# Re-measured cost figures for the list planner, and a different spacer ahead of the Pool queue's indirect scatters, in a two-layer macaron kernel

A Trainium2 kernel in Tile, reviewed for correctness before it was run.

## The reference

~~~python
import numpy as np
import jax
import jax.numpy as jnp
def _softmax(x, axis=-1):
    return jax.nn.softmax(x, axis=axis)
def _gelu(x):
    return jax.nn.gelu(x, approximate=True)
def _silu(x):
    return jax.nn.silu(x)
def _sigmoid(x):
    return jax.nn.sigmoid(x)
def _layernorm(x, axis=-1, eps=1e-05):
    m = jnp.mean(x, axis=axis, keepdims=True)
    v = jnp.var(x, axis=axis, keepdims=True)
    return (x - m) / jnp.sqrt(v + eps)
def _scatter_add(tgt, idx, src, axis=0):
    return tgt.at[idx].add(src)
def _segment_sum(src, seg, n):
    return jax.ops.segment_sum(src, seg, n)
kernel_name = 'mk_macaron_d2_jaxref_r8_38b5b1'
def setup_inputs(seed: int=0):
    np.random.seed(seed)
    _w = jnp.asarray
    def _L0_attn_setup():
        import jax, jax.numpy as jnp
        import numpy as np
        D_MODEL = 128
        NUM_HEADS = 16
        HEAD_DIM = D_MODEL // NUM_HEADS
        key = jax.random.key(seed)
        ks = jax.random.split(key, 5)
        B, S = (1, 512)
        scale = 0.02
        return {'x': jax.random.normal(ks[0], (B, S, D_MODEL), dtype=jnp.float32), 'w_q': jax.random.normal(ks[1], (D_MODEL, D_MODEL), dtype=jnp.float32) * scale, 'w_k': jax.random.normal(ks[2], (D_MODEL, D_MODEL), dtype=jnp.float32) * scale, 'w_v': jax.random.normal(ks[3], (D_MODEL, D_MODEL), dtype=jnp.float32) * scale, 'w_o': jax.random.normal(ks[4], (D_MODEL, D_MODEL), dtype=jnp.float32) * scale}
    _L0_attn_in = _L0_attn_setup()
    def _L0_ffn_setup():
        import jax, jax.numpy as jnp
        import numpy as np
        EPS = float(jnp.finfo(jnp.float32).eps)
        TOP_K = 2
        def rmsnorm(x, w):
            return x * jax.lax.rsqrt(jnp.mean(x * x, axis=-1, keepdims=True) + EPS) * w
        B, T, D_IN, D_MODEL, D_FF, D_OUT, E = (8, 128, 128, 128, 512, 128, 8)
        STD = 0.02
        key = jax.random.key(seed)
        ks = jax.random.split(key, 8)
        return {'s': jax.random.normal(ks[0], (B, T, D_IN), dtype=jnp.float32), 'W_in': STD * jax.random.normal(ks[1], (D_MODEL, D_IN), dtype=jnp.float32), 'in_norm_w': jnp.ones((D_MODEL,), dtype=jnp.float32), 'Wr': STD * jax.random.normal(ks[2], (E, D_MODEL), dtype=jnp.float32), 'expert_bias': jnp.zeros((E,), dtype=jnp.float32), 'Wg': STD * jax.random.normal(ks[3], (E, D_FF, D_MODEL), dtype=jnp.float32), 'Wu': STD * jax.random.normal(ks[4], (E, D_FF, D_MODEL), dtype=jnp.float32), 'Wd': STD * jax.random.normal(ks[5], (E, D_MODEL, D_FF), dtype=jnp.float32), 'enorm_w': jnp.ones((E, D_MODEL), dtype=jnp.float32), 'out_norm_w': jnp.ones((D_MODEL,), dtype=jnp.float32), 'W_out': STD * jax.random.normal(ks[6], (D_OUT, D_MODEL), dtype=jnp.float32)}
    _L0_ffn_in = _L0_ffn_setup()
    def _L1_attn_setup():
        import jax, jax.numpy as jnp
        import numpy as np
        EMBED_DIM = 128
        D1 = 128
        FEAT = 32
        RPE_LAYERS = 3
        LOWER = 0.99
        LN_EPS = 1e-05
        def _layernorm(h, g, b):
            mu = jnp.mean(h, axis=-1, keepdims=True)
            var = jnp.mean((h - mu) ** 2, axis=-1, keepdims=True)
            return (h - mu) * jax.lax.rsqrt(var + LN_EPS) * g + b
        key = jax.random.key(seed)
        ks = jax.random.split(key, 9)
        s = lambda k, sh: jax.random.normal(k, sh, jnp.float32) * 0.02
        return {'x': jax.random.normal(ks[0], (4, 512, EMBED_DIM), jnp.float32), 'W_uv': s(ks[1], (EMBED_DIM, 2 * D1)), 'W_o': s(ks[2], (D1, EMBED_DIM)), 'rpe_in_w': s(ks[3], (1, FEAT)), 'rpe_hid_w': s(ks[4], (RPE_LAYERS, FEAT, FEAT)), 'rpe_ln_g': jnp.ones((RPE_LAYERS, FEAT), jnp.float32), 'rpe_ln_b': jnp.zeros((RPE_LAYERS, FEAT), jnp.float32), 'rpe_out_w': s(ks[5], (FEAT, D1)), 'decay_gamma': s(ks[6], (D1,))}
    _L1_attn_in = _L1_attn_setup()
    def _L1_ffn_setup():
        import jax, jax.numpy as jnp
        import numpy as np
        DIM = 128
        def _reference_tuple_inner(x, W_r, W_k, W_v, mu_r, mu_k):
            B, T, C = x.shape
            x_prev = jnp.concatenate([jnp.zeros((B, 1, C), x.dtype), x[:, :-1, :]], axis=1)
            xr = mu_r * x + (1.0 - mu_r) * x_prev
            xk = mu_k * x + (1.0 - mu_k) * x_prev
            r = jax.nn.sigmoid(jnp.einsum('btc,dc->btd', xr, W_r))
            k = jnp.einsum('btc,dc->btd', xk, W_k)
            k_act = jnp.square(jax.nn.relu(k))
            out = r * jnp.einsum('btc,dc->btd', k_act, W_v)
            new_state = x[:, -1, :]
            return (out, new_state)
        key = jax.random.key(seed)
        ks = jax.random.split(key, 6)
        B, T, C = (8, 256, DIM)
        x = jax.random.normal(ks[0], (B, T, C), dtype=jnp.float32)
        s = 1.0 / np.sqrt(C)
        W_r = jax.random.uniform(ks[1], (C, C), jnp.float32, -s, s)
        W_k = jax.random.uniform(ks[2], (C, C), jnp.float32, -s, s)
        W_v = jax.random.uniform(ks[3], (C, C), jnp.float32, -s, s)
        mu_r = jax.random.uniform(ks[4], (C,), jnp.float32)
        mu_k = jax.random.uniform(ks[5], (C,), jnp.float32)
        return {'x': x, 'W_r': W_r, 'W_k': W_k, 'W_v': W_v, 'mu_r': mu_r, 'mu_k': mu_k}
    _L1_ffn_in = _L1_ffn_setup()
    _d = {'L0_attn_x': _L0_attn_in['x'], 'L0_attn_w_q': _L0_attn_in['w_q'], 'L0_attn_w_k': _L0_attn_in['w_k'], 'L0_attn_w_v': _L0_attn_in['w_v'], 'L0_attn_w_o': _L0_attn_in['w_o'], 'L0_ffn_W_in': _L0_ffn_in['W_in'], 'L0_ffn_in_norm_w': _L0_ffn_in['in_norm_w'], 'L0_ffn_Wr': _L0_ffn_in['Wr'], 'L0_ffn_expert_bias': _L0_ffn_in['expert_bias'], 'L0_ffn_Wg': _L0_ffn_in['Wg'], 'L0_ffn_Wu': _L0_ffn_in['Wu'], 'L0_ffn_Wd': _L0_ffn_in['Wd'], 'L0_ffn_enorm_w': _L0_ffn_in['enorm_w'], 'L0_ffn_out_norm_w': _L0_ffn_in['out_norm_w'], 'L0_ffn_W_out': _L0_ffn_in['W_out'], 'L1_attn_W_uv': _L1_attn_in['W_uv'], 'L1_attn_W_o': _L1_attn_in['W_o'], 'L1_attn_rpe_in_w': _L1_attn_in['rpe_in_w'], 'L1_attn_rpe_hid_w': _L1_attn_in['rpe_hid_w'], 'L1_attn_rpe_ln_g': _L1_attn_in['rpe_ln_g'], 'L1_attn_rpe_ln_b': _L1_attn_in['rpe_ln_b'], 'L1_attn_rpe_out_w': _L1_attn_in['rpe_out_w'], 'L1_attn_decay_gamma': _L1_attn_in['decay_gamma'], 'L1_ffn_W_r': _L1_ffn_in['W_r'], 'L1_ffn_W_k': _L1_ffn_in['W_k'], 'L1_ffn_W_v': _L1_ffn_in['W_v'], 'L1_ffn_mu_r': _L1_ffn_in['mu_r'], 'L1_ffn_mu_k': _L1_ffn_in['mu_k']}
    _x0 = _d['L0_attn_x']
    _d['L0_attn_x'] = jax.random.normal(jax.random.fold_in(jax.random.key(seed), 1), (8, 256, 128), dtype=_x0.dtype)
    del _x0
    return _d
def reference(L0_attn_x, L0_attn_w_q, L0_attn_w_k, L0_attn_w_v, L0_attn_w_o, L0_ffn_W_in, L0_ffn_in_norm_w, L0_ffn_Wr, L0_ffn_expert_bias, L0_ffn_Wg, L0_ffn_Wu, L0_ffn_Wd, L0_ffn_enorm_w, L0_ffn_out_norm_w, L0_ffn_W_out, L1_attn_W_uv, L1_attn_W_o, L1_attn_rpe_in_w, L1_attn_rpe_hid_w, L1_attn_rpe_ln_g, L1_attn_rpe_ln_b, L1_attn_rpe_out_w, L1_attn_decay_gamma, L1_ffn_W_r, L1_ffn_W_k, L1_ffn_W_v, L1_ffn_mu_r, L1_ffn_mu_k):
    def _L0_attn_ref(x, w_q, w_k, w_v, w_o):
        import jax, jax.numpy as jnp
        import numpy as np
        D_MODEL = 128
        NUM_HEADS = 16
        HEAD_DIM = D_MODEL // NUM_HEADS
        B, S, _ = x.shape
        q = x @ w_q.T
        k = x @ w_k.T
        v = x @ w_v.T
        q = q.reshape(B, S, NUM_HEADS, HEAD_DIM)
        k = k.reshape(B, S, NUM_HEADS, HEAD_DIM)
        v = v.reshape(B, S, NUM_HEADS, HEAD_DIM)
        scale = HEAD_DIM ** (-0.5)
        scores = jnp.einsum('bqhd,bkhd->bhqk', q, k) * scale
        weights = jax.nn.softmax(scores, axis=-1)
        out = jnp.einsum('bhqk,bkhd->bqhd', weights, v)
        concat = out.reshape(B, S, D_MODEL)
        return concat @ w_o.T
    def _L0_ffn_ref(s, W_in, in_norm_w, Wr, expert_bias, Wg, Wu, Wd, enorm_w, out_norm_w, W_out):
        import jax, jax.numpy as jnp
        import numpy as np
        EPS = float(jnp.finfo(jnp.float32).eps)
        TOP_K = 2
        def rmsnorm(x, w):
            return x * jax.lax.rsqrt(jnp.mean(x * x, axis=-1, keepdims=True) + EPS) * w
        B, T, _ = s.shape
        x = s.reshape(B * T, -1)
        h = rmsnorm(x @ W_in.T, in_norm_w)
        logits = h @ Wr.T
        _, idx = jax.lax.top_k(logits + expert_bias, TOP_K)
        sel = jnp.take_along_axis(logits, idx, axis=-1)
        g_topk = jax.nn.softmax(sel, axis=-1)
        N = logits.shape[0]
        gates = jnp.zeros_like(logits).at[jnp.arange(N)[:, None], idx].set(g_topk)
        out = jnp.zeros_like(h)
        for e in range(Wg.shape[0]):
            gate = jax.nn.silu(h @ Wg[e].T)
            up = h @ Wu[e].T
            oe = rmsnorm(gate * up @ Wd[e].T, enorm_w[e])
            out = out + gates[:, e:e + 1] * oe
        s_hat = rmsnorm(out, out_norm_w) @ W_out.T
        return s_hat.reshape(B, T, -1)
    def _L1_attn_ref(x, W_uv, W_o, rpe_in_w, rpe_hid_w, rpe_ln_g, rpe_ln_b, rpe_out_w, decay_gamma):
        import jax, jax.numpy as jnp
        import numpy as np
        EMBED_DIM = 128
        D1 = 128
        FEAT = 32
        RPE_LAYERS = 3
        LOWER = 0.99
        LN_EPS = 1e-05
        def _layernorm(h, g, b):
            mu = jnp.mean(h, axis=-1, keepdims=True)
            var = jnp.mean((h - mu) ** 2, axis=-1, keepdims=True)
            return (h - mu) * jax.lax.rsqrt(var + LN_EPS) * g + b
        b, n, d = x.shape
        act = jax.nn.silu
        uv = act(x @ W_uv)
        u, v = jnp.split(uv, 2, axis=-1)
        idx = jnp.arange(n, dtype=x.dtype)[:, None]
        h = act(idx @ rpe_in_w)
        for i in range(RPE_LAYERS):
            h = act(_layernorm(h, rpe_ln_g[i], rpe_ln_b[i]) @ rpe_hid_w[i])
        t = h @ rpe_out_w
        gamma = LOWER + (1.0 - LOWER) * jax.nn.sigmoid(decay_gamma)
        t = t * jnp.exp(jnp.arange(n, dtype=x.dtype)[:, None] * jnp.log(gamma)[None, :])
        L = 2 * n
        tf = jnp.fft.rfft(t, n=L, axis=0)
        vf = jnp.fft.rfft(v, n=L, axis=1)
        o = jnp.fft.irfft(tf[None] * vf, n=L, axis=1)[:, :n, :]
        return u * o @ W_o
    def _L1_ffn_ref(x, W_r, W_k, W_v, mu_r, mu_k):
        import jax, jax.numpy as jnp
        import numpy as np
        DIM = 128
        def _reference_tuple_inner(x, W_r, W_k, W_v, mu_r, mu_k):
            B, T, C = x.shape
            x_prev = jnp.concatenate([jnp.zeros((B, 1, C), x.dtype), x[:, :-1, :]], axis=1)
            xr = mu_r * x + (1.0 - mu_r) * x_prev
            xk = mu_k * x + (1.0 - mu_k) * x_prev
            r = jax.nn.sigmoid(jnp.einsum('btc,dc->btd', xr, W_r))
            k = jnp.einsum('btc,dc->btd', xk, W_k)
            k_act = jnp.square(jax.nn.relu(k))
            out = r * jnp.einsum('btc,dc->btd', k_act, W_v)
            new_state = x[:, -1, :]
            return (out, new_state)
        return _reference_tuple_inner(x, W_r, W_k, W_v, mu_r, mu_k)[0]
    x = L0_attn_x
    x = x + 0.5 * _L0_ffn_ref(_layernorm(x, axis=-1), L0_ffn_W_in, L0_ffn_in_norm_w, L0_ffn_Wr, L0_ffn_expert_bias, L0_ffn_Wg, L0_ffn_Wu, L0_ffn_Wd, L0_ffn_enorm_w, L0_ffn_out_norm_w, L0_ffn_W_out)
    x = x + _L0_attn_ref(_layernorm(x, axis=-1), L0_attn_w_q, L0_attn_w_k, L0_attn_w_v, L0_attn_w_o)
    x = x + 0.5 * _L0_ffn_ref(_layernorm(x, axis=-1), L0_ffn_W_in, L0_ffn_in_norm_w, L0_ffn_Wr, L0_ffn_expert_bias, L0_ffn_Wg, L0_ffn_Wu, L0_ffn_Wd, L0_ffn_enorm_w, L0_ffn_out_norm_w, L0_ffn_W_out)
    x = x + 0.5 * _L1_ffn_ref(_layernorm(x, axis=-1), L1_ffn_W_r, L1_ffn_W_k, L1_ffn_W_v, L1_ffn_mu_r, L1_ffn_mu_k)
    x = x + _L1_attn_ref(_layernorm(x, axis=-1), L1_attn_W_uv, L1_attn_W_o, L1_attn_rpe_in_w, L1_attn_rpe_hid_w, L1_attn_rpe_ln_g, L1_attn_rpe_ln_b, L1_attn_rpe_out_w, L1_attn_decay_gamma)
    x = x + 0.5 * _L1_ffn_ref(_layernorm(x, axis=-1), L1_ffn_W_r, L1_ffn_W_k, L1_ffn_W_v, L1_ffn_mu_r, L1_ffn_mu_k)
    return x
_drawn_inputs = setup_inputs
def setup_inputs(seed=0):
    import zlib
    import numpy as np
    out = dict(_drawn_inputs(seed))
    spreads = {'L0_ffn_in_norm_w': (1.0, 0.2),
     'L0_ffn_expert_bias': (0.0, 0.1),
     'L0_ffn_enorm_w': (1.0, 0.2),
     'L0_ffn_out_norm_w': (1.0, 0.2),
     'L1_attn_rpe_ln_g': (1.0, 0.6),
     'L1_attn_rpe_ln_b': (0.0, 0.8)}
    factors = {'L0_attn_w_q': 8.0,
     'L0_attn_w_k': 8.0,
     'L0_attn_w_v': 8.0,
     'L0_attn_w_o': 8.0,
     'L1_attn_W_uv': 8.0,
     'L1_attn_W_o': 8.0,
     'L1_attn_rpe_in_w': 8.0,
     'L1_attn_rpe_hid_w': 8.0,
     'L1_attn_rpe_out_w': 8.0,
     'L1_attn_decay_gamma': 8.0,
     'L1_ffn_W_r': 9.323,
     'L1_ffn_mu_r': 26.783,
     'L1_ffn_mu_k': 3.241}
    for name, (base, spread) in spreads.items():
        noise = np.random.default_rng([zlib.crc32(name.encode()), seed]).standard_normal(out[name].shape)
        drawn = base * np.exp(spread * noise) if base else spread * noise
        out[name] = jnp.asarray(drawn.astype(out[name].dtype))
    for name, factor in factors.items():
        out[name] = (out[name] * factor).astype(out[name].dtype)
    return out
~~~

## The kernel before

This version passed the check below.

Parts that the change does not touch are left out, as marked.

~~~python
from contextlib import ExitStack
import concourse.bass as bass
import concourse.tile as tile
from concourse import mybir
from concourse.bass import ts
from concourse.masks import make_identity
from concourse._compat import with_exitstack
F32 = mybir.dt.float32
I32 = mybir.dt.int32
AF = mybir.ActivationFunctionType
ALU = mybir.AluOpType
AX = mybir.AxisListType
PSUM = bass.MemoryType.PSUM
P = 128
B, S, D = 8, 256, 128
NTOK = B * S
TILES = NTOK // P
H, HD = 16, 8
E, DFF = 8, 512
NFC = DFF // P
FEAT, LAYERS = 32, 3
RMS_EPS = 1.1920928955078125e-07
LN_EPS = 1e-05
GAMMA_LOW = 0.99
BIG = 1e30
ROW = D + 1
WALL = 3 * DFF + D
FILL = 8
FAR = 1 << 20
REGION = NTOK + P
DUMMY = E * REGION + 1
HS_ROWS = DUMMY + P
SEG = 3 * E
NSLOT = (2 * NTOK + E * (P - 1)) // P
NFULL = -(-(NTOK - E * (P - 1)) // P)
NHALF = (NTOK + E * (P - 1)) // P
# ... lines 37 to 46 left out
TINY = 0.17
class Buf:
    def __init__(self, kind):
        self.kind, self.ap = kind, None
    def v(self, n, pattern=None, **sizes):
        ap = self.ap[:, 0:n]
        return ap.rearrange(pattern, **sizes) if pattern else ap
class Op:
    pass
class Plan:
    LAG, SLACK, SWITCH, FLIGHT, RATE = 0.15, 0.1, 1.3, 2.0, 0.25e6
    SLOT, LATE, AHEAD, ROUNDS = 3.0, (-60.0, 0.0), 0.0, 20
    def __init__(self):
        self.ops, self.state, self.bufs = [], {}, {}
    def add(self, engines, run, r=(), w=(), p=(), lag=0.0, table=None, size=0, boost=0.0):
        o = Op()
        o.engines, o.run, o.lag, o.table, o.size, o.boost = engines, run, lag, table, size, boost
        o.n, o.after, o.bufs = len(self.ops), [], []
        for x in (*r, *w, *p):
            if isinstance(x, Buf) and x not in o.bufs:
# ... lines 67 to 80 left out
        o.wait = wait
        o.flight = lag + (self.FLIGHT + size / self.RATE if size else 0.0)
        for b in wait:
            b.after.append(o)
# ... lines 85 to 197 left out
    def reverse(self, done):
# ... lines 199 to 203 left out
        while waiting:
# ... lines 205 to 211 left out
            _, o, e, s = best
            near = [x for x in waiting if was[x][1] == e and max(at[e], ready[x] + x.flight + self.LAG) <= s + self.SLACK]
            o = max(near, key=lambda x: was[x][4])
            s = max(at[e], ready[o] + o.flight + self.LAG)
# ... lines 216 to 231 left out
BANKS = 8
WIDE = {"pair": 2, "bank": 1}
KINDS = {
# ... lines 235 to 248 left out
def macaron_kernel(ctx: ExitStack, tc: tile.TileContext, a: dict, out: bass.AP):
    nc = tc.nc
    const = ctx.enter_context(tc.tile_pool(name="const", bufs=1))
    work = ctx.enter_context(tc.tile_pool(name="work", bufs=1))
    psum = ctx.enter_context(tc.tile_pool(name="psum", bufs=1, space=PSUM))
    banks = psum.tile([P, BANKS, 512], F32, tag="banks", name="banks")
    plan = Plan()
    eng = {"DVE": nc.vector, "POOL": nc.gpsimd, "ACT": nc.scalar}
    def fixed(name, shape, dt=F32):
        return const.tile(shape, dt, tag=name, name=name)
    def dve(cost, run, **k):
        return plan.add({"DVE": cost}, lambda e: run(), **k)
    def act(cost, run, **k):
        return plan.add({"ACT": cost}, lambda e: run(), **k)
    def pool(cost, run, **k):
        return plan.add({"POOL": cost}, lambda e: run(), **k)
    def pe(cost, run, **k):
        return plan.add({"PE": cost}, lambda e: run(), lag=0.12, **k)
    def dma(nbytes, run, issue=0.42, **k):
        return plan.add({"SP": issue}, lambda e: run(), size=nbytes, **k)
    def bc_last(ap, n):
        return ap.unsqueeze(len(ap.shape)).to_broadcast([*ap.shape, n])
    def sm():
        return Buf("sm")
    def load(name, shape, src=None, split=None):
        t = fixed(name, shape)
        n = 4 * P
        for x in shape[1:]:
            n *= x
        dma(n, lambda: nc.sync.dma_start(t, a[name] if src is None else src), w=[name])
        return t
    def load_col(name):
        return load(name, [P, 1], a[name].rearrange("(p o) -> p o", o=1))
    x_src = a["x"].rearrange("b (i p) c -> p (b i) c", p=P)
    out_dst = out.rearrange("b (i p) c -> p (b i) c", p=P)
    xs = fixed("xs", [P, TILES, D])
    def X(t, n=1):
        return [("x", i) for i in range(t, t + n)]
    def load_x(c):
        dma(4 * P * P * 4, lambda: nc.sync.dma_start(xs[:, ts(c, 4), :], x_src[:, ts(c, 4), :]), w=X(4 * c, 4))
    ident = fixed("ident", [P, P])
    pool(2.0, lambda: make_identity(nc, ident), w=["ident"])
    mhalf = fixed("mhalf", [P, 1])
    pool(0.3, lambda: nc.gpsimd.memset(mhalf, -0.5), w=["mhalf"])
    load_x(0)
    win = load("win", [P, D])
    inw = load_col("inw")
    wr_t = load("wr_t", [P, E])
    eb = load("eb", [P, E], a["eb"].partition_broadcast(P))
    tabc = load("tabc", [P, TABC])
    tri = load("tri", [P, P])
    load_x(1)
    load_x(2)
    load_x(3)
    tokid = fixed("tokid", [P, TILES, 2], I32)
    dma(P * 128, lambda: nc.sync.dma_start(tokid, a["tokid"]), w=["tokid"])
    ones = fixed("ones", [P, P])
    pool(0.5, lambda: nc.gpsimd.memset(ones, 1.0), w=["ones"])
    hole = fixed("hole", [P, FILL, ROW])
    def make_hole():
        nc.gpsimd.memset(hole, 0.0)
        nc.gpsimd.memset(hole[:, :, D].bitcast(I32), FAR)
    pool(3.0, make_hole, w=["hole"])
    cut = {"o": 0}
    def piece(n):
        cut["o"] += n
        return tabc[:, cut["o"] - n : cut["o"]]
    order, base, mine = piece(E), piece(E), piece(E)
    who24, reg24 = piece(SEG), piece(SEG)
    tcol, far_t, near_t, behind = piece(1), piece(1), piece(1), piece(1)
    rpe_in = load("rpe_in", [P, FEAT], a["rpe_in"].partition_broadcast(P))
    rpe_g = load("rpe_g", [P, LAYERS, FEAT], a["rpe_g"].partition_broadcast(P))
    rpe_b = load("rpe_b", [P, LAYERS, FEAT], a["rpe_b"].partition_broadcast(P))
    rpe_hid = fixed("rpe_hid", [FEAT, LAYERS, FEAT])
    dma(12288, lambda: nc.sync.dma_start(rpe_hid, a["rpe_hid"].rearrange("l i o -> i l o")), w=["rpe_hid"])
    rpe_out = fixed("rpe_out", [FEAT, D])
    dma(16384, lambda: nc.sync.dma_start(rpe_out, a["rpe_out"]), w=["rpe_out"])
    decay = load("decay", [P, D], a["decay"].partition_broadcast(P))
    csm = load("csm", [P, 3])
    idx_col, onehot = csm[:, 0:2], csm[:, 2:3]
    onw = load_col("onw")
    wout_t = load("wout_t", [P, D])
# ... lines 331 to 334 left out
    w_go = load("w_go", [P, D])
    win_r = fixed("win_r", [P, D + E])
    wmean = fixed("wmean", [P, 1])
    wrn = fixed("wrn", [P, E])
# ... lines 339 to 352 left out
    def fold_mix(name, w, mu):
        new, old = fixed(f"{name}_new", [P, D]), fixed(f"{name}_old", [P, D])
        mixes[name] = (new, old)
        def run():
            nc.vector.tensor_scalar(new, w, mu, None, ALU.mult)
            nc.vector.tensor_sub(old, w, new)
        dve(0.6, run, r=[f"rw_{name}", f"mu_{name}"], w=[f"mix_{name}"])
    def fold_rest():
        dve(
# ... lines 362 to 367 left out
    NQ = 3
    qs = [fixed(f"q{i}", [P, 4, S]) for i in range(NQ)]
    ks = [fixed(f"k{i}", [P, 4, S]) for i in range(NQ)]
    vs = [fixed(f"v{i}", [P, 2, H, 32]) for i in range(NQ)]
    NM = 4
    ms = [fixed(f"m{i}", [P, 2, 4, 32]) for i in range(NM)]
    def fill_lanes():
        def lanes(t):
            nc.gpsimd.memset(t, 0.0)
            nc.gpsimd.memset(t[:, :, :, HD : HD + 1], 1.0)
        ones_row = onehot.unsqueeze(2).to_broadcast([P, 4, S])
        for i in range(NQ):
            pool(1.9, lambda i=i: nc.gpsimd.memset(qs[i], 0.0), r=[("tab", 0, 1)], w=[("q", i)])
            pool(2.5, lambda i=i: nc.gpsimd.tensor_copy(ks[i], ones_row), r=["csm", ("tab", 0, 1)], w=[("k", i)])
            pool(2.5, lambda i=i: lanes(vs[i]), r=[("tab", 0, 1)], w=[("v", i)])
        for i in range(NM):
            pool(0.6, lambda i=i: nc.gpsimd.memset(ms[i], 0.0), r=[("tab", 0, 1)], w=[("m", i)])
    def spread(n, t0):
        bs, st = sm(), sm()
        def one(i):
            nc.vector.bn_stats(bs.v(6 * n, "p (t s) -> p t s", t=n)[:, i, :], xs[:, t0 + i, :])
        for i in range(n):
            dve(0.28, lambda i=i: one(i), r=X(t0 + i), p=[bs])
        def rest():
            b = bs.v(6 * n, "p (t s) -> p t s", t=n)
            v = nc.vector
            s = st.v(3 * n, "p (k t) -> p k t", k=3)
            v.tensor_sub(s[:, 2], b[:, :, 1], b[:, :, 4])
            v.tensor_add(s[:, 0], b[:, :, 2], b[:, :, 5])
            v.tensor_add(s[:, 1], b[:, :, 1], b[:, :, 4])
            v.scalar_tensor_tensor(s[:, 2], s[:, 2], float(D) / 4, s[:, 2], ALU.mult, ALU.mult)
            v.tensor_add(s[:, 0], s[:, 0], s[:, 2])
        dve(5 * TINY, rest, r=[bs], w=[st])
        return st
    def power(buf, n, cost=None):
        pool(
            cost or 0.35 + 0.16 * n,
            lambda: nc.gpsimd.tensor_tensor(buf.v(n), buf.v(n), mhalf.to_broadcast([P, n]), ALU.pow),
            r=["mhalf"],
            w=[buf],
        )
    def flip(src, n, dst_bank):
        for t in range(n):
            nc.tensor.transpose(dst_bank.ap[:, ts(t, P)], src(t), ident)
    def normed_t(n, t0, wide=False):
        st = spread(n, t0)
        mr = sm()
        def scales():
            s = st.v(3 * n, "p (k t) -> p k t", k=3)
            nc.vector.tensor_scalar(mr.v(n), s[:, 0], 1.0 / D, LN_EPS, ALU.mult, ALU.add)
            nc.vector.tensor_scalar(s[:, 1], s[:, 1], 0.5, None, ALU.mult)
        dve(2 * TINY, scales, r=[], w=[st, mr])
        power(mr, n)
        xn = Buf("k2")
        def one(e, i):
            eng[e].tensor_scalar(
                xn.ap[:, ts(i, D)],
                xs[:, t0 + i, :],
                st.ap[:, n + i : n + i + 1],
                mr.ap[:, i : i + 1],
                ALU.subtract,
                ALU.mult,
            )
        for i in range(n):
            plan.add(
                {"POOL": 0.79, "DVE": 0.28},
                lambda e, i=i: one(e, i),
                r=[st, mr, *X(t0 + i)],
                p=[xn],
            )
        pt = Buf("bank")
        pe(turn_(n), lambda: flip(lambda t: xn.ap[:, ts(t, D)], n, pt), r=[xn, "ident"], w=[pt])
        xt = Buf("k2")
        if not wide:
            act(act_(n * P), lambda: nc.scalar.copy(xt.v(n * P), pt.v(n * P)), r=[pt], w=[xt])
            return xt
        m = n // 2
# ... lines 445 to 458 left out
    def begin_layer(f):
        L = layer[f] = {}
# ... lines 461 to 472 left out
    def dispatch(f, t0, n, half):
        L = layer[f]
# ... lines 475 to 500 left out
        dve(
            TINY,
            lambda: nc.vector.tensor_copy(
                ll.v(n * E, "p (i j e) -> p i j e", i=2, j=m), parts()[:, :, :, D:wide]
            ),
            r=[ph],
            w=[ll],
        )
        sq, ss = Buf("k2"), sm()
        def square(t):
            nc.scalar.activation(sq.ap[:, ts(t, D)], h.ap[:, ts(t, D)], AF.Square, accum_out=ss.ap[:, t : t + 1])
        for t in range(n):
            act(act_(D, 0.2), lambda t=t: square(t), r=[h], p=[sq, ss])
        ri = sm()
        dve(
            TINY,
            lambda: nc.vector.scalar_tensor_tensor(ri.v(n), ss.v(n), 1.0 / D, z.v(n), ALU.mult, ALU.add),
            r=[ss, z],
            w=[ri],
        )
        power(ri, n)
        hrow = Buf("row")
        def rows():
            return hrow.v(n * 2 * ROW, "p (t k r) -> p t k r", t=n, k=2)
        plan.add(
            {"POOL": 0.5, "DVE": TINY},
            lambda e: eng[e].tensor_copy(rows()[:, :, :, D].bitcast(I32), tokid[:, t0 : t0 + n, :]),
            r=["tokid", h],
            p=[hrow],
        )
        def scaled(t):
            u = h.ap[:, ts(t, D)].unsqueeze(1).to_broadcast([P, 2, D])
            nc.scalar.activation(rows()[:, t, :, 0:D], u, AF.Copy, scale=ri.ap[:, t : t + 1])
        for t in range(n):
            act(act_(2 * D, 0.09), lambda t=t: scaled(t), r=[h, ri], p=[hrow])
        lg, sel, one, mask = sm(), sm(), Buf("sm"), sm()
        sh, sh2 = [P, n, E], [P, n, 2, E]
        posi = sm()
        gate = sm()
        L["gates"][t0] = (gate, n)
        def choice():
            v = nc.vector
            g = lg.v(n * E, "p (t e) -> p t e", t=n)
            v.tensor_mul(g, ll.v(n * E, "p (t e) -> p t e", t=n), bc_last(ri.v(n), E))
            lb = mask.v(n * E, "p (t e) -> p t e", t=n)
            o2 = one.v(n * 2 * E, "p (t k e) -> p t k e", t=n, k=2)
            v.tensor_add(lb, g, eb.unsqueeze(1).to_broadcast(sh))
            mx = sel.ap[:, 2 * n : 3 * n]
            eq = gate.v(n * E, "p (t e) -> p t e", t=n)
            for k in range(2):
                v.tensor_reduce(mx, lb, AX.X, ALU.max)
                v.tensor_tensor(eq, lb, bc_last(mx, E), ALU.is_equal)
                v.tensor_mul(eq, eq, order.unsqueeze(1).to_broadcast(sh))
                v.tensor_reduce(mx, eq, AX.X, ALU.max)
                v.tensor_tensor(o2[:, :, k, :], eq, bc_last(mx, E), ALU.is_equal)
                if k == 0:
                    v.scalar_tensor_tensor(lb, o2[:, :, 0, :], -BIG, lb, ALU.mult, ALU.add)
            v.tensor_add(lb, o2[:, :, 0, :], o2[:, :, 1, :])
            v.memset(mask.ap[:, n * E : (n + 1) * E], 0.0)
        dve(14 * TINY + 0.2, choice, r=[ll, ri, "eb", "tabc"], w=[lg, sel, one, mask, gate])
        pr = Buf("bank")
        carry = fixed(f"carry{tag}", [P, E])
        before = L["carry"]
        L["carry"] = carry
        name = ("carry", tag)
        prev = L.get("carry_name", "tabc")
        L["carry_name"] = name
        def ranks():
            m = mask.v((n + 1) * E, "p (t e) -> p t e", t=n + 1)
            r = pr.v((n + 1) * E, "p (t e) -> p t e", t=n + 1)
            nc.tensor.matmul(r, tri, m, start=True, stop=False)
# ... lines 572 to 575 left out
            nc.tensor.matmul(
                r, ident, before.unsqueeze(1).to_broadcast([P, n + 1, E]), start=False, stop=True
            )
        pe(mm_(n + 2, 1), ranks, r=[mask, "tri", "ones", "ident", prev], w=[pr])
        def place():
            v = nc.vector
            r = pr.v((n + 1) * E, "p (t e) -> p t e", t=n + 1)
            o2 = one.v(n * 2 * E, "p (t k e) -> p t k e", t=n, k=2)
            v.tensor_copy(carry, r[:, n])
            both = gate.v(n * 2 * E, "p (t k e) -> p t k e", t=n, k=2)
            v.tensor_mul(both, r[:, 0:n].unsqueeze(2).to_broadcast(sh2), o2)
            pos = posi.v(2 * n, "p (t k) -> p t k", t=n)
# ... lines 588 to 590 left out
        def selected():
            v = nc.vector
            o2 = one.v(n * 2 * E, "p (t k e) -> p t k e", t=n, k=2)
            both = gate.v(n * 2 * E, "p (t k e) -> p t k e", t=n, k=2)
            g = lg.v(n * E, "p (t e) -> p t e", t=n)
            v.tensor_mul(both, g.unsqueeze(2).to_broadcast(sh2), o2)
            s = sel.v(2 * n, "p (t k) -> p t k", t=n)
            v.tensor_reduce(s, both, AX.X, ALU.add)
            mx = sel.ap[:, 2 * n : 3 * n]
            v.tensor_reduce(mx, s, AX.X, ALU.max)
            v.tensor_sub(gate.v(2 * n, "p (t k) -> p t k", t=n), s, bc_last(mx, 2))
        dve(4 * TINY + 0.1, selected, r=[lg, one], w=[sel, gate])
        for t in range(n):
            for k in range(2):
                def scatter(t=t, k=k):
                    apart()
                    ins = nc.gpsimd.indirect_dma_start(
                        out=L["hs"],
                        out_offset=bass.IndirectOffsetOnAxis(
                            ap=posi.ap[:, 2 * n + 2 * t + k : 2 * n + 2 * t + k + 1].bitcast(I32), axis=0
                        ),
                        in_=rows()[:, t, k, :],
                        in_offset=None,
                    )
                    alone(ins, [f"hs{f}_{half}"], [f"hs{f}_0", f"hs{f}_1", f"hsr{f}_0"])
                    if not half:
                        L["sent"].append(ins.ins.name)
                pool(0.97, scatter, r=[hrow, posi], p=[("hs", f, half)], lag=2.2, boost=0.0 if half else Plan.AHEAD)
    gap = fixed("gap", [1, 1])
    def apart():
        nc.gpsimd.memset(gap, 0.0)
    def alone(ins, joins, ignores):
        for g in ignores:
            tc.declare_no_dep(ins.ins, group=g, reason="rows of their own")
        for g in joins:
            tc.add_to_no_dep_group(g, ins.ins)
    def gates_exp(f, half, after=()):
        L = layer[f]
        for t0, (gate, n) in L["gates"].items():
            if (t0 >= TILES // 2) != bool(half) or (f, t0) in gates_done:
                continue
            gates_done[f, t0] = g = fixed(f"gates{f}_{t0}", [P, n, 2])
            act(
                act_(2 * n),
                lambda gate=gate, n=n: nc.scalar.activation(gate.v(2 * n), gate.v(2 * n), AF.Exp),
                w=[gate],
                r=list(after),
                table="exp",
            )
            def rest(gate=gate, n=n, g=g):
                v = nc.vector
                mx = gate.ap[:, 2 * n : 3 * n]
                e = gate.v(2 * n, "p (t k) -> p t k", t=n)
                v.tensor_reduce(mx, e, AX.X, ALU.add)
                v.reciprocal(mx, mx)
# ... lines 646 to 648 left out
    def table(f, stage):
        L = layer[f]
# ... lines 651 to 693 left out
        def slots():
# ... lines 695 to 711 left out
            v.tensor_mul(oh.v(segs), oh.v(segs), who24[:, 0:segs])
            v.tensor_reduce(acc[:, 1:2], oh.v(segs), AX.X, ALU.add)
            v.tensor_scalar(acc[:, 2:3], le[:, segs : segs + 1], far_t, near_t, ALU.mult, ALU.add)
            v.tensor_add(tab[:, 0:1], acc[:, 0:1], acc[:, 2:3])
            v.tensor_copy(tab[:, 1:2], acc[:, 1:2])
        dve(13 * TINY, slots, r=[("nblk", f, stage), "tabc"], w=[*bufs, ("tab", f, stage)])
        L["tab"][stage] = tab
        if stage == 0:
            return
        at = sm()
        def ends():
            v = nc.vector
            v.tensor_mul(at.v(E), carry, mine)
            v.tensor_reduce(at.ap[:, E : E + 1], at.v(E), AX.X, ALU.add)
            v.tensor_tensor(at.ap[:, E + 1 : E + 2].bitcast(I32), at.ap[:, E : E + 1], behind, ALU.add)
        dve(3 * TINY, ends, r=["tabc", name], w=[at])
        def fill():
            apart()
            ins = nc.gpsimd.indirect_dma_start(
                out=L["hs"],
                out_offset=bass.IndirectOffsetOnAxis(ap=at.ap[:, E + 1 : E + 2].bitcast(I32), axis=0),
                in_=hole.rearrange("p r w -> p (r w)"),
                in_offset=None,
            )
            alone(ins, [f"hs{f}_1"], [f"hs{f}_0", f"hs{f}_1", f"hsr{f}_0"])
        pool(0.97, fill, r=[at, "hole"], p=[("hs", f, 1)], lag=2.5)
    SP = mybir.EngineType.SP
    behind_data = mybir.DependencyInfo(mybir.DependencyClass.Sync, mybir.DependencyReason.DATA)
    def slot(f, t, silu):
        L = layer[f]
        early = t < NFULL
        stage = 0 if early else 1
        tab = L["tab"][stage]
        hst, w, wd = Buf("hst"), Buf("w"), Buf("wd")
        need = [("hs", f, 0)] if early else [("hs", f, 0), ("hs", f, 1)]
        values = {}
        def registers():
            _, (row, e) = nc.values_load_multi_w_load_instructions(
                tab[t : t + 1, 0:2], engines=[SP], min_val=0, max_val=HS_ROWS - P
            )
            values["row"], values["e"] = row, nc.s_assert_within(e, 0, E - 1)
        def rows():
            ins = nc.sync.dma_start(hst.ap, L["hs"][bass.ds(values["row"], P), :])
            if early:
                alone(ins, [f"hsr{f}_0"], [f"hs{f}_1"])
                for name in L["sent"]:
                    tc.add_manual_dep(ins.ins, name, behind_data, reason="rows of the first half")
        def part(to, lo, hi):
            nc.sync.dma_start(to.ap, a["wall"][bass.ds(values["e"], 1), :, lo:hi].rearrange("o p f -> p (o f)"))
        regs = Buf("regs")
        plan.add({"SP": 0.55}, lambda e: registers(), r=[("tab", f, stage)], w=[regs])
        dma(P * ROW * 4, rows, r=[regs, *need], w=[hst])
        dma(P * 2 * DFF * 4, lambda: part(w, 0, 2 * DFF), r=[regs], w=[w])
        dma(P * (DFF + D) * 4, lambda: part(wd, 2 * DFF, WALL), r=[regs], w=[wd])
        pt, ht = Buf("bank"), Buf("d")
        pe(turn_(1), lambda: nc.tensor.transpose(pt.v(P), hst.ap[:, 0:D], ident), r=[hst, "ident"], w=[pt])
        plan.add(
            {"ACT": act_(P, 0.09), "DVE": dve_(P)},
            lambda e: nc.scalar.activation(ht.ap, pt.v(P), AF.Copy, scale=inw)
            if e == "ACT"
            else nc.vector.tensor_scalar(ht.ap, pt.v(P), inw, None, ALU.mult),
            r=[pt, "inw"],
            w=[ht],
        )
        pair, sg, hg = Buf("pair"), Buf("k2"), Buf("k2")
        def gate_up():
            for half in range(2):
                for k in range(NFC):
                    nc.tensor.matmul(
                        pair.ap[:, half, ts(k, P)],
                        w.ap[:, half * DFF + k * P : half * DFF + k * P + P],
                        ht.ap,
                        start=True,
# ... lines 785 to 787 left out
        if silu:
            act(
                act_(DFF),
                lambda: nc.scalar.activation(sg.v(DFF), pair.ap[:, 0], AF.Silu),
                p=[pair],
# ... lines 793 to 803 left out
        else:
# ... lines 805 to 820 left out
            dve(
                dve_(DFF),
                lambda: nc.vector.scalar_tensor_tensor(
                    hg.v(DFF), sg.v(DFF), 0.5, pair.ap[:, 1], ALU.mult, ALU.mult
                ),
                r=[("u", f, t), sg],
                p=[pair],
                w=[hg],
            )
        py, yrow, sq = Buf("bank"), Buf("yrow"), Buf("d")
        def down():
            for k in range(NFC):
                nc.tensor.matmul(
                    py.v(D),
                    hg.ap[:, ts(k, P)],
                    wd.ap[:, ts(k, D)],
                    start=(k == 0),
                    stop=(k == NFC - 1),
                )
        pe(mm_(4, P), down, r=[hg, wd], w=[py])
        act(
            act_(D, 0.2),
            lambda: nc.scalar.activation(sq.ap, py.v(D), AF.Square, accum_out=yrow.ap[:, D : D + 1]),
            r=[py],
            w=[sq, yrow],
        )
        dve(
            dve_(D),
            lambda: nc.vector.tensor_mul(yrow.ap[:, 0:D], py.v(D), wd.ap[:, DFF : DFF + D]),
            r=[py, wd],
            p=[yrow],
        )
        def scatter():
            apart()
            ins = nc.gpsimd.indirect_dma_start(
                out=L["y2"],
                out_offset=bass.IndirectOffsetOnAxis(ap=hst.ap[:, D : D + 1].bitcast(I32), axis=0),
                in_=yrow.ap,
                in_offset=None,
                bounds_check=2 * NTOK - 1,
                oob_is_err=False,
            )
            late = t >= NHALF
            alone(ins, [f"y{f}_{int(late)}"], [f"y{f}_0", f"y{f}_1", *([f"yr{f}"] if late else [])])
            if not late:
                L["given"].append(ins.ins.name)
        late = t >= NHALF
        turn = (NSLOT if late else NHALF) - 1 - t
        pool(
            0.97,
            scatter,
            r=[hst, yrow],
            p=[("y", f, int(late))],
            lag=2.2,
            boost=Plan.SLOT * turn + (Plan.LATE[f] if late else 0.0),
        )
    def combine(f, t0, n, half):
        L = layer[f]
        y = Buf("row")
        def Y():
            return y.v(2 * n * ROW, "p (k t r) -> p k t r", k=2, t=n)
        for k in range(2):
            def fetch(k=k):
                r = k * NTOK + t0 * P
                ins = nc.sync.dma_start(Y()[:, k], L["y2"][r : r + n * P, :].rearrange("(t p) c -> p t c", p=P))
                if not half:
                    alone(ins, [f"yr{f}"], [f"y{f}_1"])
                    for name in L["given"]:
                        tc.add_manual_dep(ins.ins, name, behind_data, reason="rows of the first half")
            need = [("y", f, 0), ("y", f, 1)] if half else [("y", f, 0)]
            dma(n * P * ROW * 4, fetch, r=need, p=[y])
        cf, acc = sm(), Buf("k2")
        gs = [(g0, gates_done[f, g0], L["gates"][g0][1]) for g0 in L["gates"] if (f, g0) in gates_done]
        g0, g, gn = next(x for x in gs if x[0] <= t0 < x[0] + x[2])
# ... lines 895 to 910 left out
        def part1(t):
            nc.vector.scalar_tensor_tensor(
                acc.ap[:, ts(t, D)],
                Y()[:, 1, t, 0:D],
                cf.ap[:, n + t : n + t + 1],
                acc.ap[:, ts(t, D)],
                ALU.mult,
                ALU.add,
            )
        for t in range(n):
            plan.add(
                {"ACT": act_(D, 0.09), "POOL": 0.79, "DVE": 0.28},
                lambda e, t=t: part0(e, t),
                r=[y, cf],
                p=[acc, ("acc", f, t0, t)],
            )
        for t in range(n):
            dve(0.28, lambda t=t: part1(t), r=[y, cf], p=[acc], w=[("acc", f, t0, t)])
        pt, at = Buf("bank"), Buf("k2")
        pe(turn_(n), lambda: flip(lambda t: acc.ap[:, ts(t, D)], n, pt), r=[acc, "ident"], w=[pt])
        act(act_(n * P), lambda: nc.scalar.copy(at.v(n * P), pt.v(n * P)), r=[pt], w=[at])
        sq, ri = Buf("k2"), sm()
        def square(t):
            nc.scalar.activation(sq.ap[:, ts(t, D)], acc.ap[:, ts(t, D)], AF.Square, accum_out=ri.ap[:, t : t + 1])
        for t in range(n):
            act(act_(D, 0.2), lambda t=t: square(t), r=[acc], p=[sq, ri])
        dve(
            TINY,
            lambda: nc.vector.tensor_scalar(ri.v(n), ri.v(n), 1.0 / D, RMS_EPS, ALU.mult, ALU.add),
            w=[ri],
        )
        power(ri, n)
        pp = Buf("bank")
        def out_():
            for t in range(n):
                nc.tensor.matmul(pp.ap[:, ts(t, D)], at.ap[:, ts(t, P)], wout_o, start=True, stop=True)
        pe(mm_(n, D), out_, r=[at, "wout_o"], w=[pp])
        def add(t):
            x = xs[:, t0 + t, :]
            nc.vector.scalar_tensor_tensor(x, pp.ap[:, ts(t, D)], ri.ap[:, t : t + 1], x, ALU.mult, ALU.add)
        for t in range(n):
            dve(0.28, lambda t=t: add(t), r=[pp, ri], w=X(t0 + t))
    heads = {n: [tc.dram_tile([P, S], F32, name=f"{n}d{i}") for i in range(2)] for n in ("q", "k")}
    def project(b):
        i = b % NQ
        xt = normed_t(2, 2 * b)
        for name, w, dst in (("q", wq_t, qs[i]), ("k", wk_t, ks[i])):
            pp, t = Buf("bank"), Buf("k1")
            pe(
# ... lines 960 to 994 left out
    SCALE = HD**-0.5
    def attend(seqs, lead):
# ... lines 997 to 1016 left out
        def set_(parts):
            r, w = [], []
            for kind, s, js, pair in parts:
# ... lines 1020 to 1023 left out
                w.append(pair)
            def run():
                for _, _, _, pair in parts:
                    pair.v2 = pair.ap.rearrange("p j (i k) -> p j i k", i=2)
# ... lines 1028 to 1037 left out
        def turn_top(s):
            b, g = steps[s]
            pt, qa = Buf("bank"), Buf("k1")
            qas[s] = qa
            def run():
                for i in range(2):
                    nc.tensor.transpose(
# ... lines 1045 to 1065 left out
        def average(s):
            b, g = steps[s]
            po = Buf("bank")
            def run():
                for i in range(2):
                    for j in range(4):
# ... lines 1072 to 1122 left out
        LO, HI = (0, 1), (2, 3)
# ... lines 1124 to 1143 left out
    def channel_mix(f, c, store=False):
# ... lines 1145 to 1166 left out
        act(act_(512), lambda: nc.scalar.activation(ka.v(512), pk.v(512), AF.Relu), r=[pk], w=[ka])
        def square(e):
            k = ka.v(512)
            if e == "ACT":
# ... lines 1171 to 1212 left out
    def filter_parts():
# ... lines 1214 to 1222 left out
        )
        act(act_(D) + 1.3, lambda: nc.scalar.activation(lg.ap, lg.ap, AF.Ln), w=[lg], table="ln")
        def powers():
            for i in range(2):
                nc.scalar.activation(decs.ap[:, ts(i, D)], lg.ap, AF.Exp, scale=idx_col[:, i : i + 1])
        act(2 * act_(D), powers, r=[lg, "csm"], w=[decs, "decs"], table="exp")
        cur = Buf("sm")
        def first(cur=cur):
            for i in range(2):
                nc.scalar.activation(
                    cur.ap[:, ts(i, FEAT)], rpe_in, AF.Silu, scale=idx_col[:, i : i + 1]
                )
        act(2 * act_(FEAT), first, r=["rpe_in", "csm", "decs"], w=[cur], table="silu")
        for l in range(LAYERS + 1):
            if l < LAYERS:
                mv = sm()
                def normed(cur=cur, mv=mv):
                    v = nc.vector
                    for i in range(2):
                        v.bn_stats(mv.ap[:, 6 * i : 6 * i + 6], cur.ap[:, ts(i, FEAT)])
                    for i in range(2):
                        v.bn_aggr(mv.ap[:, 12 + 2 * i : 14 + 2 * i], mv.ap[:, 6 * i : 6 * i + 6])
                    for i in range(2):
                        v.tensor_scalar(
                            mv.ap[:, 16 + i : 17 + i], mv.ap[:, 13 + 2 * i : 14 + 2 * i], LN_EPS, None, ALU.add
                        )
                dve(1.2, normed, r=[cur], w=[mv])
                pool(
                    0.7,
                    lambda mv=mv: nc.gpsimd.tensor_tensor(
                        mv.ap[:, 16:18], mv.ap[:, 16:18], mhalf.to_broadcast([P, 2]), ALU.pow
                    ),
                    r=["mhalf"],
                    w=[mv],
                )
                def scaled(cur=cur, mv=mv, l=l):
                    v = nc.vector
                    c = cur.v(2 * FEAT, "p (i f) -> p i f", i=2)
                    for i in range(2):
                        v.tensor_scalar(
                            c[:, i],
                            c[:, i],
                            mv.ap[:, 12 + 2 * i : 13 + 2 * i],
                            mv.ap[:, 16 + i : 17 + i],
                            ALU.subtract,
                            ALU.mult,
                        )
                    sh = [P, 2, FEAT]
                    v.tensor_mul(c, c, rpe_g[:, l : l + 1, :].to_broadcast(sh))
                    v.tensor_add(c, c, rpe_b[:, l : l + 1, :].to_broadcast(sh))
                dve(0.8, scaled, r=[mv, "rpe_g", "rpe_b"], w=[cur])
            pt, t = Buf("bank"), Buf("k1")
            def turn(cur=cur, pt=pt):
                for i in range(2):
                    nc.tensor.transpose(pt.ap[0:FEAT, ts(i, P)], cur.ap[:, ts(i, FEAT)], ident)
            pe(0.2, turn, r=[cur, "ident"], w=[pt])
            dve(dve_(S), lambda pt=pt, t=t: nc.vector.tensor_copy(t.ap[0:FEAT, :], pt.ap[0:FEAT, 0:S]), r=[pt], w=[t])
            pn = Buf("bank")
            if l < LAYERS:
                def hidden(t=t, pn=pn, l=l):
# ... lines 1283 to 1286 left out
                pe(0.2, hidden, r=[t, "rpe_hid"], w=[pn])
                cur = Buf("sm")
                act(
                    act_(2 * FEAT),
                    lambda cur=cur, pn=pn: nc.scalar.activation(cur.v(2 * FEAT), pn.v(2 * FEAT), AF.Silu),
                    r=[pn],
                    w=[cur],
                    table="silu",
                )
# ... lines 1296 to 1399 left out
    HALF = TILES // 2
# ... lines 1401 to 1445 left out
    with tc.manual_schedule(engines=None):
        for o, e, takes, _, _ in todo:
            for b in takes:
# ... lines 1449 to 1455 left out
                b.ap = work.tile(shape, F32, tag=f"{b.kind}{place[b]}", name=f"{b.kind}_{o.n}")
            o.run(e)
TABC = 3 * E + 2 * SEG + 4
def _constants():
# ... lines 1460 to 1473 left out
    tabc = np.concatenate(
        [
            np.tile(row, (P, 1)),
            own[:, None] == e[None, :],
            np.tile(np.concatenate([np.tile(e, 3), np.tile(REGION * e + 1, 3)]), (P, 1)),
# ... lines 1479 to 1493 left out
def kernel(**inputs):
# ... lines 1495 to 1537 left out
    for name, v in laid.items():
# ... lines 1539 to 1541 left out
        args[name] = nc.dram_tensor(f"in_{name}_dram", v.shape, dt, kind="ExternalInput").ap()
    out = nc.dram_tensor("out_0_dram", (B, S, D), F32, kind="ExternalOutput").ap()
# ... lines 1544 to 1548 left out
~~~

## The change

The kernel orders its own work with a cost-driven planner, and this version brings the planner's figures closer to measured times: Pool fills and copies, small DVE chains, squared sums on ScalarE, DMA issue time on SP and the DMA rate. The planner should then choose a tighter order and better buffer places. The spacer issued before every indirect scatter becomes a register move on the Pool sequencer instead of a one-element memset, so it no longer occupies the Pool datapath or an SBUF tile.

~~~diff
--- before.py
+++ after.py
@@ -53,9 +53,9 @@
         return ap.rearrange(pattern, **sizes) if pattern else ap
 class Op:
     pass
 class Plan:
-    LAG, SLACK, SWITCH, FLIGHT, RATE = 0.15, 0.1, 1.3, 2.0, 0.25e6
+    LAG, SLACK, SWITCH, FLIGHT, RATE = 0.15, 0.1, 1.3, 2.0, 0.28e6
     SLOT, LATE, AHEAD, ROUNDS = 3.0, (-60.0, 0.0), 0.0, 20
     def __init__(self):
         self.ops, self.state, self.bufs = [], {}, {}
     def add(self, engines, run, r=(), w=(), p=(), lag=0.0, table=None, size=0, boost=0.0):
@@ -286,9 +286,9 @@
         return [("x", i) for i in range(t, t + n)]
     def load_x(c):
         dma(4 * P * P * 4, lambda: nc.sync.dma_start(xs[:, ts(c, 4), :], x_src[:, ts(c, 4), :]), w=X(4 * c, 4))
     ident = fixed("ident", [P, P])
-    pool(2.0, lambda: make_identity(nc, ident), w=["ident"])
+    pool(1.0, lambda: make_identity(nc, ident), w=["ident"])
     mhalf = fixed("mhalf", [P, 1])
     pool(0.3, lambda: nc.gpsimd.memset(mhalf, -0.5), w=["mhalf"])
     load_x(0)
     win = load("win", [P, D])
@@ -307,9 +307,9 @@
     hole = fixed("hole", [P, FILL, ROW])
     def make_hole():
         nc.gpsimd.memset(hole, 0.0)
         nc.gpsimd.memset(hole[:, :, D].bitcast(I32), FAR)
-    pool(3.0, make_hole, w=["hole"])
+    pool(1.1, make_hole, w=["hole"])
     cut = {"o": 0}
     def piece(n):
         cut["o"] += n
         return tabc[:, cut["o"] - n : cut["o"]]
@@ -376,11 +376,11 @@
             nc.gpsimd.memset(t, 0.0)
             nc.gpsimd.memset(t[:, :, :, HD : HD + 1], 1.0)
         ones_row = onehot.unsqueeze(2).to_broadcast([P, 4, S])
         for i in range(NQ):
-            pool(1.9, lambda i=i: nc.gpsimd.memset(qs[i], 0.0), r=[("tab", 0, 1)], w=[("q", i)])
-            pool(2.5, lambda i=i: nc.gpsimd.tensor_copy(ks[i], ones_row), r=["csm", ("tab", 0, 1)], w=[("k", i)])
-            pool(2.5, lambda i=i: lanes(vs[i]), r=[("tab", 0, 1)], w=[("v", i)])
+            pool(1.0, lambda i=i: nc.gpsimd.memset(qs[i], 0.0), r=[("tab", 0, 1)], w=[("q", i)])
+            pool(1.1, lambda i=i: nc.gpsimd.tensor_copy(ks[i], ones_row), r=["csm", ("tab", 0, 1)], w=[("k", i)])
+            pool(1.2, lambda i=i: lanes(vs[i]), r=[("tab", 0, 1)], w=[("v", i)])
         for i in range(NM):
             pool(0.6, lambda i=i: nc.gpsimd.memset(ms[i], 0.0), r=[("tab", 0, 1)], w=[("m", i)])
     def spread(n, t0):
         bs, st = sm(), sm()
@@ -396,13 +396,13 @@
             v.tensor_add(s[:, 0], b[:, :, 2], b[:, :, 5])
             v.tensor_add(s[:, 1], b[:, :, 1], b[:, :, 4])
             v.scalar_tensor_tensor(s[:, 2], s[:, 2], float(D) / 4, s[:, 2], ALU.mult, ALU.mult)
             v.tensor_add(s[:, 0], s[:, 0], s[:, 2])
-        dve(5 * TINY, rest, r=[bs], w=[st])
+        dve(0.6, rest, r=[bs], w=[st])
         return st
     def power(buf, n, cost=None):
         pool(
-            cost or 0.35 + 0.16 * n,
+            cost or 0.4 + 0.16 * n,
             lambda: nc.gpsimd.tensor_tensor(buf.v(n), buf.v(n), mhalf.to_broadcast([P, n]), ALU.pow),
             r=["mhalf"],
             w=[buf],
         )
@@ -415,9 +415,9 @@
         def scales():
             s = st.v(3 * n, "p (k t) -> p k t", k=3)
             nc.vector.tensor_scalar(mr.v(n), s[:, 0], 1.0 / D, LN_EPS, ALU.mult, ALU.add)
             nc.vector.tensor_scalar(s[:, 1], s[:, 1], 0.5, None, ALU.mult)
-        dve(2 * TINY, scales, r=[], w=[st, mr])
+        dve(0.25, scales, r=[], w=[st, mr])
         power(mr, n)
         xn = Buf("k2")
         def one(e, i):
             eng[e].tensor_scalar(
@@ -509,9 +509,9 @@
         sq, ss = Buf("k2"), sm()
         def square(t):
             nc.scalar.activation(sq.ap[:, ts(t, D)], h.ap[:, ts(t, D)], AF.Square, accum_out=ss.ap[:, t : t + 1])
         for t in range(n):
-            act(act_(D, 0.2), lambda t=t: square(t), r=[h], p=[sq, ss])
+            act(act_(D), lambda t=t: square(t), r=[h], p=[sq, ss])
         ri = sm()
         dve(
             TINY,
             lambda: nc.vector.scalar_tensor_tensor(ri.v(n), ss.v(n), 1.0 / D, z.v(n), ALU.mult, ALU.add),
@@ -556,9 +556,9 @@
                 if k == 0:
                     v.scalar_tensor_tensor(lb, o2[:, :, 0, :], -BIG, lb, ALU.mult, ALU.add)
             v.tensor_add(lb, o2[:, :, 0, :], o2[:, :, 1, :])
             v.memset(mask.ap[:, n * E : (n + 1) * E], 0.0)
-        dve(14 * TINY + 0.2, choice, r=[ll, ri, "eb", "tabc"], w=[lg, sel, one, mask, gate])
+        dve(3.1, choice, r=[ll, ri, "eb", "tabc"], w=[lg, sel, one, mask, gate])
         pr = Buf("bank")
         carry = fixed(f"carry{tag}", [P, E])
         before = L["carry"]
         L["carry"] = carry
@@ -614,12 +614,12 @@
                     )
                     alone(ins, [f"hs{f}_{half}"], [f"hs{f}_0", f"hs{f}_1", f"hsr{f}_0"])
                     if not half:
                         L["sent"].append(ins.ins.name)
-                pool(0.97, scatter, r=[hrow, posi], p=[("hs", f, half)], lag=2.2, boost=0.0 if half else Plan.AHEAD)
-    gap = fixed("gap", [1, 1])
+                pool(1.05, scatter, r=[hrow, posi], p=[("hs", f, half)], lag=2.2, boost=0.0 if half else Plan.AHEAD)
+    gap = nc.gpsimd.alloc_register("gap")
     def apart():
-        nc.gpsimd.memset(gap, 0.0)
+        nc.gpsimd.reg_mov(gap, 0)
     def alone(ins, joins, ignores):
         for g in ignores:
             tc.declare_no_dep(ins.ins, group=g, reason="rows of their own")
         for g in joins:
@@ -733,9 +733,9 @@
                 in_=hole.rearrange("p r w -> p (r w)"),
                 in_offset=None,
             )
             alone(ins, [f"hs{f}_1"], [f"hs{f}_0", f"hs{f}_1", f"hsr{f}_0"])
-        pool(0.97, fill, r=[at, "hole"], p=[("hs", f, 1)], lag=2.5)
+        pool(1.05, fill, r=[at, "hole"], p=[("hs", f, 1)], lag=2.5)
     SP = mybir.EngineType.SP
     behind_data = mybir.DependencyInfo(mybir.DependencyClass.Sync, mybir.DependencyReason.DATA)
     def slot(f, t, silu):
         L = layer[f]
@@ -759,11 +759,11 @@
         def part(to, lo, hi):
             nc.sync.dma_start(to.ap, a["wall"][bass.ds(values["e"], 1), :, lo:hi].rearrange("o p f -> p (o f)"))
         regs = Buf("regs")
         plan.add({"SP": 0.55}, lambda e: registers(), r=[("tab", f, stage)], w=[regs])
-        dma(P * ROW * 4, rows, r=[regs, *need], w=[hst])
-        dma(P * 2 * DFF * 4, lambda: part(w, 0, 2 * DFF), r=[regs], w=[w])
-        dma(P * (DFF + D) * 4, lambda: part(wd, 2 * DFF, WALL), r=[regs], w=[wd])
+        dma(P * ROW * 4, rows, issue=0.36, r=[regs, *need], w=[hst])
+        dma(P * 2 * DFF * 4, issue=0.36, run=lambda: part(w, 0, 2 * DFF), r=[regs], w=[w])
+        dma(P * (DFF + D) * 4, issue=0.36, run=lambda: part(wd, 2 * DFF, WALL), r=[regs], w=[wd])
         pt, ht = Buf("bank"), Buf("d")
         pe(turn_(1), lambda: nc.tensor.transpose(pt.v(P), hst.ap[:, 0:D], ident), r=[hst, "ident"], w=[pt])
         plan.add(
             {"ACT": act_(P, 0.09), "DVE": dve_(P)},
@@ -838,9 +838,9 @@
                     stop=(k == NFC - 1),
                 )
         pe(mm_(4, P), down, r=[hg, wd], w=[py])
         act(
-            act_(D, 0.2),
+            act_(D, 0.02),
             lambda: nc.scalar.activation(sq.ap, py.v(D), AF.Square, accum_out=yrow.ap[:, D : D + 1]),
             r=[py],
             w=[sq, yrow],
         )
@@ -866,9 +866,9 @@
                 L["given"].append(ins.ins.name)
         late = t >= NHALF
         turn = (NSLOT if late else NHALF) - 1 - t
         pool(
-            0.97,
+            1.05,
             scatter,
             r=[hst, yrow],
             p=[("y", f, int(late))],
             lag=2.2,
@@ -932,9 +932,9 @@
         sq, ri = Buf("k2"), sm()
         def square(t):
             nc.scalar.activation(sq.ap[:, ts(t, D)], acc.ap[:, ts(t, D)], AF.Square, accum_out=ri.ap[:, t : t + 1])
         for t in range(n):
-            act(act_(D, 0.2), lambda t=t: square(t), r=[acc], p=[sq, ri])
+            act(act_(D), lambda t=t: square(t), r=[acc], p=[sq, ri])
         dve(
             TINY,
             lambda: nc.vector.tensor_scalar(ri.v(n), ri.v(n), 1.0 / D, RMS_EPS, ALU.mult, ALU.add),
             w=[ri],
@@ -1245,9 +1245,9 @@
                     for i in range(2):
                         v.tensor_scalar(
                             mv.ap[:, 16 + i : 17 + i], mv.ap[:, 13 + 2 * i : 14 + 2 * i], LN_EPS, None, ALU.add
                         )
-                dve(1.2, normed, r=[cur], w=[mv])
+                dve(0.7, normed, r=[cur], w=[mv])
                 pool(
                     0.7,
                     lambda mv=mv: nc.gpsimd.tensor_tensor(
                         mv.ap[:, 16:18], mv.ap[:, 16:18], mhalf.to_broadcast([P, 2]), ALU.pow
@@ -1269,9 +1269,9 @@
                         )
                     sh = [P, 2, FEAT]
                     v.tensor_mul(c, c, rpe_g[:, l : l + 1, :].to_broadcast(sh))
                     v.tensor_add(c, c, rpe_b[:, l : l + 1, :].to_broadcast(sh))
-                dve(0.8, scaled, r=[mv, "rpe_g", "rpe_b"], w=[cur])
+                dve(1.4, scaled, r=[mv, "rpe_g", "rpe_b"], w=[cur])
             pt, t = Buf("bank"), Buf("k1")
             def turn(cur=cur, pt=pt):
                 for i in range(2):
                     nc.tensor.transpose(pt.ap[0:FEAT, ts(i, P)], cur.ap[:, ts(i, FEAT)], ident)
~~~

## The check

The check is the build for the chip, then a run in the instruction-level simulator with its race detector on. The run must end, and the outputs must be finite and agree with the reference within bounds. The ways it can end:

A. it passes
B. a data race: two accesses to the same memory (SBUF, PSUM or DRAM) that nothing orders, a PSUM bank conflict among them
C. a semaphore race: a wait that different increments can meet, or an increment or clear that is not ordered with a wait and can change what the wait sees
D. deadlock or hang: instructions wait on each other for ever, whether the build finds the cycle, the simulator stops, or the run times out
E. NaN or inf turns up in an output or on the way
F. wrong values: finite, but they differ from the reference by more than the check allows
G. a read of memory that was never written or still holds another tile's data, or an access out of bounds
H. the build refuses the kernel: no space, an operand or instruction that the hardware rules do not allow, or a check of the builder such as low-precision accumulation
I. the chip stops the program with an error

## The review, before the run

The diff has two parts: numbers that only the planner reads, and the new body of `apart()`.

**Call shapes.** `dma(nbytes, run, issue=0.42, **k)` now receives `issue=0.36, run=lambda: ...` by keyword. `r` and `w` still pass through `**k`, so the dependencies are unchanged. `act_(D)` with one argument is already used in `filter_parts`. No operand, shape, dtype or access pattern of a compute instruction changes.

**New order, same dependencies.** Costs change the order, the engine choice and the buffer places. Each op still declares the same `r`, `w` and `p`. The emission loop walks one global list, `for o, e, takes, _, _ in todo`, and Tile derives waits from the accesses traced in that order. Each engine's order is a subsequence of one topological order, so engine order and slot release should form no cycle. Work tiles use one tag per place, `f"{b.kind}{place[b]}"`, so a reused place waits for its former accessors.

**Hand-declared exemptions.** These are the real danger in a reorder, because `alone()` removes edges.
- First-half hs scatters against early slot reads: `need` holds `("hs", f, 0)`, so all 16 scatters (8 tiles × 2) have run and are in `L["sent"]` when `rows()` adds its Sync edges. Safe in any order.
- Second-half scatters and `fill` against early reads: early means `t < NFULL`, with NFULL = ceil((2048 − 8·127)/128) = 9. These are blocks filled entirely by the first half, so the rows are disjoint whatever the timing.
- Late y scatters against first-half fetches: late starts at NHALF = (2048 + 1016)//128 = 23. The fetch reads `("y", f, 0)` and takes edges from every name in `L["given"]`. This is independent of cost.

**Registers on SP.** Two registers per slot stay live until the last DMA that reads them. A new order could load many slots early, but `regs = Buf("regs")` is a planned resource read by all three DMAs, which should bound the live count.

**The spacer.** The old memset wrote `gap`, which nobody read, so no other tile's data depended on it. It could add a Pool self-wait that hid a missing edge. The scatter's own inputs, `posi`, `hrow`, `hst` and `yrow`, are still ordinary tiles whose waits Tile emits on the DMA itself. If an earlier wait was elided because Pool had already observed that tick, Tile recomputes this for the new stream. The register is written only on Pool and never read. If dead-code elimination drops the move, the scatters become adjacent, which no visible line forbids for correctness. Register instructions already pass through Tile on SP in `registers()`. One permanent Pool register is a small demand, and an SBUF tile is freed.

**PSUM.** Banks are slices of a single `banks` tile, so Tile tracks accesses to them. Start and stop flags are unchanged, and the groups that accumulate are each issued within a single PE op, as in `down()` and `ranks()`.

**Numerics.** Engine choice may move between POOL, DVE and ACT for `one`, `part0` and `ht`. The formula is the same in fp32. A routing flip from rounding is possible only at a near tie.

**Uninitialised reads.** `qs`, `ks`, `vs`, `ms` and `hole` keep their `w=` keys. Lower costs do not remove those edges.

**Least trust.** `alloc_register("gap")` with `reg_mov` is the weakest place: whether the builder accepts a never-read register inside the manual schedule, and whether the old memset masked an ordering between scatters. Second is the unseen planner code, under an order it has not produced before.

Chances: A 0.79, B 0.05, C 0.03, D 0.03, E 0.01, F 0.02, G 0.02, H 0.04, I 0.01.

Forecast: A

## The result

The version passed the check. It also gave the right result on a Trainium2 chip.

## Which parts matter

Each of these was run through the same check:

- the change without its part at lines 57 to 290 (from `LAG, SLACK, SWITCH, FLIGHT, RATE = 0.15, 0.1, 1.3, 2.0, 0.25e6`) of the kernel before: passed the check
- the change without its part at lines 311 to 400 (from `pool(3.0, make_hole, w=["hole"])`) of the kernel before: passed the check
- the change without its part at lines 560 to 737 (from `dve(14 * TINY + 0.2, choice, r=[ll, ri, "eb", "tabc"], w=[lg, sel, one`) of the kernel before: passed the check

## Why

Most of the diff is numbers. `pool(1.0, ...)`, `dve(3.1, choice, ...)`, `issue=0.36` and `RATE` feed the planner, and no `r`, `w` or `p` list changes. A cost can alter the order, the engine and the buffer place, but not what an op declares or computes. The form `issue=0.36, run=lambda: ...` binds to `def dma(nbytes, run, issue=0.42, **k)`, with `r` and `w` still passed on.

The riskiest places are those where `alone()` removes edges, because a new order could expose them.

**Early slot reads.** `rows()` adds an edge for each name in `L["sent"]`, a list filled while scatters are emitted. What makes it complete is that `need` contains `("hs", f, 0)`, which places all 16 first-half scatters before the read. Without that key, a cheaper cost could emit the read against a short list and let it run ahead of a scatter. The exempted second-half writes are disjoint as long as the stage 0 table lists full blocks first; most of the lines that build it are left out. The first half places 2048 rows, so at least (2048 − 1016)/128 = 8.06 blocks are full, hence at least 9, and `early = t < NFULL` reads no more than that guaranteed number.

**First-half fetches of `y2`.** `L["given"]` is protected in the same way by `need = ... [("y", f, 0)]`. First-half rows touch at most 3064//128 = 23 blocks, so the `late` scatters from slot 23 on carry no row that this fetch reads, provided the tables list those blocks first; that ordering is in lines left out.

**Exempted writes against writes.** Scatter rows come from ranks made unique by `tri` and `carry`; the lines that fill `posi` from them are left out. `ends()` adds the final count to `behind`, so `fill()` appears to write past the last used row. The values of `behind` are left out. In `y2`, every row id is a token and choice pair. Filler rows hold `FAR`, which is 1048576, and are dropped by `bounds_check=2 * NTOK - 1` with `oob_is_err=False`.

**Register values on SP.** `values` is written in `registers()` and read by three later DMAs. The key `regs` orders them: `w=[regs]` on the one side and `r=[regs, ...]` on the other.

**The spacer.** The old memset wrote `gap`, which nothing in the printed lines read, so no other tile's data depended on it. `reg_mov(gap, 0)` writes a register that nothing reads either. The scatter's operands `posi`, `hrow`, `hst` and `yrow` are ordinary tiles whose writers are ordered by tracked accesses.

The runs agree. The whole change passed. So did the change without lines 57 to 290, without lines 311 to 400, and without lines 560 to 737, the last of which keeps the memset spacer. The kernel before had passed as well. Five sets of costs and both spacers therefore hold.

Some things stay open. The register spacer was put back to the memset only together with the old costs in its part, so it was not isolated. The other changes, such as the `issue` figures, `act_(D)`, `power` and the filter costs, were not left out separately; that is not run. Two scatters with no spacer at all is not run. Most of the planner's code is left out, so its handling of buffer reuse under new orders rests on these passes. Any gain in time is not shown.

## On a chip

The version gave the right result on a Trainium2 chip, so the result as run there is settled, though no time is shown. A simulator pass alone would leave open how the exempted DMAs really interleave: the Trainium skill, "DMA: Bandwidth & Descriptors", says that a shared engine or queue does not order two DMAs and that only the full completion count shows the data has landed. Here that rests on the manual edges and the disjoint rows in the code.

## The review in hindsight

The review was right. Its deciding step was to separate costs from dependencies, "Each op still declares the same `r`, `w` and `p`", and then to look where edges are removed by hand. The counts NFULL = 9 and NHALF = 23 gave the read exemptions a ground that does not rely on timing, though the slot order they assume is in lines left out, and it noticed that `need` makes `L["sent"]` complete before the read.

There is one real gap. It checked exempted reads against writes but not exempted writes against writes. `alone()` also frees the scatters of `hs` from each other and from `fill`, and the scatters of `y2` from each other. The unique ranks, the offset in `ends()` and the `bounds_check` on `FAR` rows were the lines to cite.

Its doubt about a never-read register being refused was reasonable: nothing printed settled it, and the build accepted it.

## What to carry to other kernels

When only the costs of a planner change, check that the declared reads and writes are untouched. Then check every place where edges are removed by hand, writes against writes as well as reads against writes: any pair left without an edge that nothing else orders must touch disjoint rows, whatever the order. A list of names gathered during emission, such as `L["sent"]`, must be complete when its reader uses it; where a planner reorders emission, check that a declared dependency puts every contributor before the reader. Do not count on a shared queue to order two DMAs; the Trainium skill, "DMA: Bandwidth & Descriptors", says it does not.
